# A change to a kernel

A Trainium2 kernel in raw Bass. Each change is traced through the code before it is run; then its result is given, and at the end why.

## The inputs

From the reference program:

~~~python
kernel_name = 'mk_flamingo_gated_d4_seqx_r4_1551c4'
~~~

The reference program's inputs, by name, type and shape:

~~~text
x: float32 [2, 1024, 256]
ctx_1024: float32 [2, 77, 256]
mask_BxS2_bf1: bool [2, 77]
g_xattn: float32 [4]
g_ffn: float32 [4]
L0_xattn_fm_w: float32 [16, 16]
L0_xattn_fm_b: float32 [16]
L0_xattn_fc_w: float32 [256, 512]
L0_xattn_fc_b: float32 [256]
L0_ffn_wg_red: float32 [16, 256]
L0_ffn_wg: float32 [8, 16]
L0_ffn_w1: float32 [8, 256, 1024]
L0_ffn_b1: float32 [8, 1024]
L0_ffn_w2: float32 [8, 1024, 256]
L0_ffn_b2: float32 [8, 256]
L1_xattn_W_lin: float32 [512, 256]
L1_xattn_b_lin: float32 [256]
L1_xattn_W_gate: float32 [512, 256]
L1_xattn_b_gate: float32 [256]
L1_ffn_gate_w: float32 [8, 256]
L1_ffn_w_gate: float32 [8, 256, 352]
L1_ffn_w_up: float32 [8, 256, 352]
L1_ffn_w_down: float32 [8, 352, 256]
L1_ffn_sw_gate: float32 [256, 352]
L1_ffn_sw_up: float32 [256, 352]
L1_ffn_sw_down: float32 [352, 256]
L1_ffn_shared_gate_w: float32 [1, 256]
L2_xattn_WQ: float32 [16, 256, 64]
L2_xattn_WK: float32 [16, 256, 64]
L2_xattn_WV: float32 [16, 256, 64]
L2_xattn_WO: float32 [1024, 256]
L2_ffn_w1: float32 [1024, 256]
L2_ffn_conv_w: float32 [1024, 1, 3]
L2_ffn_conv_b: float32 [1024]
L2_ffn_w2: float32 [256, 1024]
L3_xattn_g_x: float32 [256]
L3_xattn_b_x: float32 [256]
L3_xattn_g_l: float32 [256]
L3_xattn_b_l: float32 [256]
L3_xattn_Wq: float32 [256, 1024]
L3_xattn_Wkv: float32 [256, 2048]
L3_xattn_Wout: float32 [1024, 256]
L3_xattn_g_o: float32 [256]
L3_xattn_b_o: float32 [256]
L3_ffn_cn_w1: float32 [256, 256]
L3_ffn_cn_b1: float32 [256]
L3_ffn_cn_w2: float32 [256, 128]
L3_ffn_cn_b2: float32 [128]
L3_ffn_cn_w3: float32 [128, 64]
L3_ffn_cn_b3: float32 [64]
L3_ffn_cn_w4: float32 [64, 1]
L3_ffn_cn_b4: float32 [1]
L3_ffn_gc_w1: float32 [256, 128]
L3_ffn_gc_b1: float32 [128]
L3_ffn_gc_w2: float32 [128, 64]
L3_ffn_gc_b2: float32 [64]
L3_ffn_gc_w3: float32 [64, 1]
L3_ffn_gc_b3: float32 [1]
L3_ffn_adaptive_range: float32 [1]
~~~

## The kernel

This version passes the check below. Parts that the changes do not touch are left out, as marked.

~~~python
from contextlib import ExitStack
import numpy as np
import concourse.bass as bass
from concourse import mybir
F32 = mybir.dt.float32
BF16 = mybir.dt.bfloat16
U8 = mybir.dt.uint8
U32 = mybir.dt.uint32
ALU = mybir.AluOpType
ACT = mybir.ActivationFunctionType
AX = mybir.AxisListType
P = 128
B, S, D = 2, 1024, 256
# ... lines 14 to 18 left out
C = 77
# ... lines 20 to 44 left out
def build(nc, A, out, stages=ALL_STAGES):
    ctx = ExitStack()
    with ctx:
        def sb(name, shape, dt=F32):
            return ctx.enter_context(nc.sbuf_tensor(name, shape, dt))
        def sem(name):
            return ctx.enter_context(nc.semaphore(name))
        X = sb("x_res", [P, NT, D])
# ... lines 53 to 68 left out
        WE = sb("w_even", [P, 9216])
# ... lines 70 to 74 left out
        PS = ctx.enter_context(nc.psum_tensor("ps", [P, 8, 512], F32))
        def cut(region, at, *shape, rows=P, dt=F32):
            n = int(np.prod(shape))
            words = n if dt == F32 else n // 2
            v = region[0:rows, at:at + words]
            if dt != F32:
                v = v.bitcast(dt)
            if len(shape) == 2:
                v = v.rearrange("p (a b) -> p a b", a=shape[0])
            if len(shape) == 3:
                v = v.rearrange("p (a b c) -> p a b c", a=shape[0], b=shape[1])
            return v
        s0_bd = cut(WE, 0, 2, P)
        s0_fct = cut(WE, 256, NG, D)
        s0_kf = cut(WE, 1280, NG, B * C)
        s0_fcb = cut(WE, 1896, D)
        s0_sgr = cut(WE, 2152, P)
        s0_zb = cut(WE, 2280, 1)
# ... lines 93 to 98 left out
        s4_wk = cut(WE, 0, KD, H * DH)
        s4_wv = cut(WE, 2048, KD, H * DH)
        s4_wqt = cut(WE, 4096, 8, D)
        s4_wo = cut(WE, 6144, 8, D)
        s4_caus = cut(WE, 8192, GC)
# ... lines 104 to 110 left out
        s1_w = [(cut(r, at, KD, HID0), cut(r, at + 2048, HID0 // P, D)) for r, at in ((WO, 0), (WO, 4096), (WE, 0))]
# ... lines 112 to 146 left out
        es_i = cut(AR, RP + 880 + 9 * NSL, NSL).bitcast(U32)
        es_n = cut(AR, RP + 880 + 10 * NSL, NSL)
        es_t = cut(AR, RP + 880 + 11 * NSL, NSL).bitcast(U32)
        rid_p = cut(AR, RP + 880 + 13 * NSL, 1)
        es_pg = cut(AR, RP + 882 + 13 * NSL, NSL, 2)
        es_xg = cut(AR, RP + 882 + 15 * NSL, NSL, 2)
        row_no = cut(small, 140, 1)
        s3_y2 = cut(AR, 5120, NT, D)
        s2_w = cut(WE, 4096, 4, 512)
        s2_b = cut(WE, 6144, 512)
        s2_sq = cut(AR, 0, B, S, rows=C)
        s2_a = cut(AR, 2048, B, S, rows=C)
        s2_t = cut(AR, 4096, 2, 512, rows=C)
        s2_xp = cut(AR, 5120, 8, 512)
        s2_cw = cut(AR, 9216, B, 512, rows=C)
        s2_z = cut(AR, 10240, 2, 512)
        s2_hg = cut(AR, 11264, 2, 512)
        s2_d = cut(AR, 12288, 2, D)
        s2_n, s2_eps, s2_r = cut(small, 128, B, 4), cut(small, 136, 1), cut(small, 96, NT)
        otf = OT[:, :, :].rearrange("p c n -> p (c n)")
        s3_w = [(cut(r, at, KD, 2 * I1), cut(r, at + 1408, 3, D)) for r, at in ((WO, 0), (WO, 2176), (WO, 4352), (otf, 0))]
        s3_a = [cut(AR, 1536 * i, 3, 512) for i in range(2)]
        s3_s = cut(AR, 3072, 2, 512)
        s3_gw = cut(AR, 4096, KD, E1A)
        s5_w1 = cut(WO, 0, KD, HID2)
        s5_w2 = cut(WO, 2048, HID2 // P, D)
        s5_w2i = cut(WO, 5120, HID2 // P, D, dt=BF16)
        s5_y = [cut(AR, 8192 * b, HID2 // P, S) for b in range(B)]
        s5_q2f = [OT[:, i, :] for i in range(2)]
        s5_q2 = [OT[:, 2, 512 * i:512 * i + 512].bitcast(BF16) for i in range(2)]
        s5_q2t = [OT[:, 3, 512 * i:512 * i + 512].bitcast(BF16).rearrange("p (a b) -> p a b", a=HID2 // P) for i in range(2)]
        xnf = XNE[:, :, :].rearrange("p a b -> p (a b)")
        s5_cw = cut(small, 256, HID2 // P, 4)
        s5_n = cut(small, 288, 16)
        s5_nb, s5_mg = cut(small, 544, NT), cut(small, 560, 1)
        s5_am, s5_sc, s5_is = cut(small, 304, NT), cut(small, 320, NT), cut(small, 336, NT)
        s5_m2, s5_c2, s5_o2 = cut(small, 352, NT), cut(small, 368, NT), cut(small, 384, NT)
# ... lines 184 to 190 stand in the diff
        s6_pt = [[cut(AR, 4608 * i + 2304 * h, NKT, 2 * P) for h in range(2)] for i in range(2)]
        s6_ptc = [cut(AR, 4608 * i, 2, NKT * 2 * P)[0:C, :, 8 * 2 * P:NKT * 2 * P] for i in range(2)]
        s6_k = [cut(AR, 9216 + 1024 * i, S) for i in range(2)]
        s6_v = [cut(AR, 11264 + 1152 * i, NKT, P) for i in range(2)]
        s6_r = [cut(AR, 13568 + 256 * i, 2 * P) for i in range(2)]
        s6_rb = [cut(AR, 14080 + 256 * i, 4, DH) for i in range(2)]
        s6_z = [cut(AR, 14592 + 512 * i, 2, D) for i in range(2)]
        s6_cnt = cut(AR, 15616, KD, B * C)
        s6_mb = small[:, 568:568 + 40].bitcast(U8)[:, 0:B * C].rearrange("p (b c) -> p b c", b=B)
        s6_cn = cut(WO, 2048, B, D, rows=C)
        cx_st, cx_mv = cut(small, 448, B, 6, rows=C), cut(small, 460, B, 2, rows=C)
        cx_ve, cx_sd, cx_rs = cut(small, 464, B, rows=C), cut(small, 466, B, rows=C), cut(small, 468, B, rows=C)
        s6_ot = [cut(xnf, S * c, S) for c in range(4)] + [OT[:, c, :] for c in range(4)]
        s6_gb = cut(small, 400, 4, KD)
        s6_cm, s6_nm = cut(small, 420, 2, 2), cut(small, 424, 2, 2)
        s6_sm, s6_rc = cut(small, 428, 2, 4), cut(small, 436, 2, 4)
        psf = PS[:, :, :].rearrange("p a n -> p (a n)")
        s6_sc = [psf[:, 0:KV], psf[:, 5 * 512 - KV:5 * 512]]
        s6_main = [psf[:, 0:S], psf[:, 3 * 512:3 * 512 + S]]
        at2 = PS[:, 2, 0:C]
        s6_both = bass.AP(tensor=at2.tensor, offset=at2.offset, ap=[at2.ap[0], [512 - C, 2], [1, C]])
        s7_w1 = cut(WO, 0, KD, D)
        s7_w2 = cut(WO, 512, KD, P)
        s7_w3 = cut(WO, 768, 64)
        s7_w4 = cut(WO, 832, 1)
        s7_w4b = cut(WO, 840, P)
        s7_g1 = cut(WO, 1000, KD, P)
        s7_g2 = cut(WO, 1256, 64)
        s7_g3 = cut(WO, 1320, 1, rows=64)
        s7_g3b = cut(WO, 1328, P, rows=64)
        s7_b = cut(WO, 1500, 9)
        s7_b3 = cut(WO, 1512, 9)
        s7_o = XNT
        s7_h1 = cut(AR, 0, KD, T)
        s7_h2 = cut(AR, 4096, T)
        s7_h3 = cut(AR, 6144, 2, 512)
        s7_c = cut(AR, 8192, T)
# ... lines 228 to 235 left out
        yt_dram = {st: nc.dram_tensor(f"token_rows{st}", [SPARE + top * T, D], F32).ap() for st, top in ((1, 1), (3, 2))}
        vo_dram = nc.dram_tensor("vo_rows", [2, B, H, C, D], F32).ap()
        const_in, head_in = sem("const_in"), sem("head_in")
        x_in = [sem(f"rows{g}_in") for g in range(4)]
        ln_nb, ln_xa, fcb_sb, x0_b = sem("ln_nb"), sem("ln_xa"), sem("fcb_sb"), sem("x0_b")
        fct_in = sem("fct_in")
        stage_end = sem("stage_end")
        memset_done = sem("memset_done")
        dve_chain = sem("dve_chain")
        act_chain = sem("act_chain")
        wa_in = {s: sem(f"wa{s}_in") for s in (1, 3)}
        w_in = [sem(f"w{s}_in") for s in range(8)]
        ln_var, ln_std, ln_xn = sem("ln_var"), sem("ln_std"), sem("ln_xn")
        ln_tr, ln_fa, ln_fv = sem("ln_tr"), sem("ln_fa"), sem("ln_fv")
        prep_mm, prep_sb = sem("prep_mm"), sem("prep_sb")
        vo_mm, vo_sb, vo_in = sem("vo_mm"), sem("vo_sb"), sem("vo_in")
        vo_out = [sem(f"vo_out{u}") for u in range(4)]
        we_in = {(s, i): sem(f"we{s}_{i}_in") for s, i in ((3, 1),)}
        h0_m, h0_e = sem("h0_m"), sem("h0_e")
        at_s, at_sub, at_exp, at_p = sem("at_s"), sem("at_sub"), sem("at_exp"), sem("at_p")
        at_tr, at_pta, at_ptv, at_o, at_add = (sem("at_tr"), sem("at_pta"), sem("at_ptv"), sem("at_o"), sem("at_add"))
        gt_mm, gt_sb = sem("gt_mm"), sem("gt_sb")
        dn_mm, dn_add = sem("dn_mm"), sem("dn_add")
        op0_sb, gv_sb = sem("op0_sb"), sem("gv_sb")
        lg_mm, lg_sa, lg_sv, lg_tr, sg3 = sem("lg_mm"), sem("lg_sa"), sem("lg_sv"), sem("lg_tr"), sem("sg3")
        tot_sb, row_pos = sem("tot_sb"), sem("row_pos")
        x2_ss, x2_x, x2_n = sem("x2_ss"), sem("x2_x"), sem("x2_n")
        x2_d = sem("x2_d")
        gv_ss, gv_n = sem("gv_ss"), sem("gv_n")
        rt_e, rt_x = sem("rt_e"), sem("rt_x")
        tanh_done = sem("tanh_done")
        x2_mm, x2_act, x2_dve = sem("x2_mm"), sem("x2_act"), sem("x2_dve")
        g3_mm, g3_act, g3_dve = sem("g3_mm"), sem("g3_act"), sem("g3_dve")
        q5_q, q5_tr, q5_t = sem("q5_q"), sem("q5_tr"), sem("q5_t")
        h5_mm, h5_y0, h5_y1, h5_y = sem("h5_mm"), sem("h5_y0"), sem("h5_y1"), sem("h5_y")
        t5_tr, t5_c, t5_f, t5_q, t5_q2, t5_tr2, t5_q2t, t5_o, t5_add = (
            sem("t5_tr"), sem("t5_c"), sem("t5_f"), sem("t5_q"), sem("t5_q2"), sem("t5_tr2"), sem("t5_q2t"), sem("t5_o"), sem("t5_add"))
# ... lines 273 to 279 stand in the diff
        n7_mm, n7_act, n7_dve = sem("n7_mm"), sem("n7_act"), sem("n7_dve")
        out_done = sem("out_done")
        per, base = {}, {}
        s1n = SLOTS[1] if 1 in stages else 0
        left = {"ps_sel": s1n > 0, "ps_mm": 2 * (s1n > 0), "pos_sb": s1n > 0, "tx_mm": s1n, "tx_sb": s1n,
                "mu_mm": 8 * s1n, "mu_act": 8 * s1n, "mu_sb": 0, "md_mm": SUB * s1n, "md_sb": SUB * s1n}
        for nm, v in left.items():
            per[nm, 1] = per[nm, 3] = sem(nm)
            base[nm, 1], base[nm, 3] = 0, int(v)
        for nm, each in (("xs_in", 16), ("ys_out", 16 * SUB)):
            for i in range(2):
                per[nm, 1, i] = per[nm, 3, i] = sem(f"{nm}{i}")
                base[nm, 1, i], base[nm, 3, i] = 0, each * ((s1n + 1 - i) // 2)
        for i in range(max(WBUF.values())):
            turns = (s1n + WBUF[1] - 1 - i) // WBUF[1] if i < WBUF[1] else 0
            for nm, each in (("w1_in", 32), ("w2_in", 16)):
                per[nm, 1, i] = per[nm, 3, i] = sem(f"{nm}{i}")
                base[nm, 1, i], base[nm, 3, i] = 0, each * turns
        yg_in, yg_base = x_in, {1: 16, 3: 32}
        xs_out = {st: [sem(f"xs{st}_out{j}") for j in range(2)] for st in (1, 3)}
        zero_out, rid_mm, rid_sb = sem("zero_out"), sem("rid_mm"), sem("rid_sb")
        ends = {s: i + 1 for i, s in enumerate(stages)}
        def meet(eng, s):
            eng.drain().then_inc(stage_end, 1)
            eng.wait_ge(stage_end, 4 * ends[s])
        ln_no = {}
        n = 0
        for s in stages:
            ln_no[s] = n
            n += 1 if s not in (5, 6) else 2
        half_no = {s: i for i, s in enumerate(x for x in stages if x != 5)}
        xn_no, m = {}, 0
        for s in stages:
            xn_no[ln_no[s]] = m
            m += 1
        tr_no, n = {}, 0
        for s in stages:
# ... lines 317 to 531 left out
        def _(pe):
            def mm(o, lhsT, rhs, start=True, stop=True, **kw):
                return pe.matmul(o, lhsT, rhs, start=start, stop=stop, **kw)
# ... lines 535 to 587 left out
            def attention(s, score, fill=None):
                t0 = NT * at_no[s]
                SCR, region, VO = (WE, SC0, s0_vo) if s == 0 else (AR, SC4, s4_vo)
# ... lines 591 to 981 left out
                    last = pe.transpose(PS[:, bank, j * P:(j + 1) * P], XN[:, 4 * g + j, k * P:(k + 1) * P], ident[:, :])
                last.then_inc(ln_tr, 1)
            def stage6():
                tr = tr_no[6]
                pe.wait_ge(w_in[6], 16 * 7)
                pe.wait_ge(cn6_f, 1)
                pe.wait_ge(ln_fa, 4 * tr + 2)
                pe.wait_ge(ln_fv, 4 * tr + 2)
                def piece(n, j, bank):
                    b, c = divmod(n, 8)
                    kind, lo, hi = PIECES[j]
                    if kind != "v":
                        w = s6_wq if kind == "q" else s6_wk
                        for k in range(KD):
                            last = mm(PS[:, bank, 0:hi - lo], w[:, k, c * P:(c + 1) * P], XNT[:, k, b * S + lo:b * S + hi], start=(k == 0), stop=(k == 1))
                        return last
                    for i in range(lo, hi):
                        for k in range(KD):
                            lhs = XNT[:, k, b * S + i * P:b * S + (i + 1) * P] if i < 8 else s6_cnt[:, k, b * C:(b + 1) * C]
                            rows = P if i < 8 else C
                            last = mm(PS[0:rows, bank, (i - lo) * P:(i - lo + 1) * P], lhs, s6_wv[:, k, c * P:(c + 1) * P], start=(k == 0), stop=(k == 1))
                    if lo == 0:
                        for k in range(KD):
                            last = mm(PS[:, bank, 2 * P:2 * P + C], s6_wk[:, k, c * P:(c + 1) * P], s6_cnt[:, k, b * C:(b + 1) * C], start=(k == 0), stop=(k == 1))
                    return last
                def free_bank(key):
                    t = r6_no[key]
                    if t >= 3:
                        copied(pe, r6_keys[t - 3])
                    return r6_bank(key)
                def scores(u):
                    n, qt = divmod(u, 8)
                    if qt == 0 and n == 0:
                        pe.wait_ge(c6_sb, 8)
                    elif qt == 0:
                        copied(pe, ("w", n, 6))
                        copied(pe, ("w", n, 7))
# ... lines 1019 to 1030 stand in the diff
                    src = s6_p[u % 2][i // 2]
                    for j in range(4):
                        c0 = (i % 2) * 512 + j * P + (C if i >= 2 else 0)
                        last = pe.transpose(PS[:, bank, j * P:(j + 1) * P], src[:, c0:c0 + P], ident[:, :])
                    last.then_inc(r6_mm, 1)
                def ctx_turn(u):
                    pe.wait_ge(a6_p, 2 * u + 2)
                    bank = free_bank(("c", u))
                    pe.transpose(PS[0:C, bank, 0:P], s6_p[u % 2][0][:, S:KV], ident[:, :])
                    pe.transpose(PS[0:C, bank, P:2 * P], s6_p[u % 2][1][:, 0:C], ident[:, :]).then_inc(r6_mm, 1)
                def sums_turn(g):
                    pe.wait_ge(a6_rb, g + 1)
                    bank = free_bank(("r", g))
                    for i in range(2):
                        last = pe.transpose(PS[:, bank, i * P:(i + 1) * P], s6_rb[g % 2][:, 2 * i:2 * i + 2].rearrange("p h d -> p (h d)"), ident[:, :])
                    last.then_inc(r6_mm, 1)
                def weigh(g):
                    n = g // 4
                    copied(pe, ("p", 2 * g + 1, 1))
                    copied(pe, ("p", 2 * g + 1, 3))
                    bank = free_bank(("v", g))
                    for i in range(NKT):
                        rows = P if i < NKT - 1 else C
                        for h in range(2):
                            r = 64 * h
                            last = mm(PS[r:r + 64, bank, 0:2 * P], s6_v[n % 2][0:rows, i, r:r + 64], s6_pt[g % 2][h][0:rows, i], start=(i == 0), stop=(i == NKT - 1))
                    last.then_inc(r6_mm, 1)
                def project(g):
                    copied(pe, ("v", g))
                    bank = free_bank(("o", g))
                    for i in range(2):
                        q0 = 2 * P * (g % 4) + i * P
                        for c in range(8):
                            last = mm(PS[:, bank, i * D:(i + 1) * D], s6_ot[c][:, q0:q0 + P], s6_wout[:, c], start=(c == 0), stop=(c == 7))
                    last.then_inc(r6_mm, 1)
                for j in range(8):
                    piece(0, j, j).then_inc(c6_mm, 1)
# ... lines 1068 to 1199 left out
        def _(act):
            chain = [0]
            def link(ins):
                chain[0] += 1
                ins.then_inc(act_chain, 1)
                act.wait_ge(act_chain, chain[0])
# ... lines 1206 to 1209 left out
            def logits_copy(st, g):
                rows = E0 if st == 1 else E1A
                act.wait_ge(lg_mm, 4 * gt_no[st] + g + 1)
                act.activation(rt_lg[0:rows, g * 512:(g + 1) * 512], PS[0:rows, 2 * g, :], ACT.Copy).then_inc(lg_sa, 1)
            def layer_norm(s):
                row_scale(ln_no[s])
                act.wait_ge(ln_nb, half_no[s] + 1)
                for g, tiles in enumerate(((8, 9, 10, 11), (12, 13), (14, 15), ())):
# ... lines 1218 to 1222 left out
                    act.activation(XNT[:, 0, g * 512:(g + 1) * 512], PS[:, 2 * g, :], ACT.Copy).then_inc(ln_fa, 1)
                if s in (1, 3):
                    logits_copy(s, 2)
            def attention(s, ahead=None, behind=None):
                t0 = NT * at_no[s]
                SCR, region = (WE, SC0) if s == 0 else (AR, SC4)
                pr = cut(SCR, region, 3, HC)
                pt = cut(SCR, region + 3 * HC, 2, NF * P)
                for t in range(NT + 2):
# ... lines 1232 to 1253 left out
                    if t >= 2:
# ... lines 1255 to 1258 left out
                        act.activation(pt[:, u % 2, 0:8 * P], PS[:, 4:6, :].rearrange("p a n -> p (a n)"), ACT.Copy).then_inc(at_pta, 1)
            def stage0():
# ... lines 1261 to 1272 left out
                for i in range(2, 8):
                    act.wait_ge(vo_mm, 9 + i)
                    act.activation(vo_t[:, 0:2, i], PS[0:C, i, :].rearrange("p (a d) -> p a d", a=2), ACT.Copy).then_inc(vo_sb, 1)
# ... lines 1276 to 1288 left out
                def behind(t):
# ... lines 1290 to 1292 left out
                    if t == 2:
                        for v in range(8):
                            h, i = divmod(v, 4)
                            act.wait_ge(vo_mm, 16 + 8 * h + 5 + i)
                            act.activation(vo_t[:, 2 + h, i:8:4], PS[0:C, 4 + i, :].rearrange("p (a d) -> p a d", a=2), ACT.Copy).then_inc(vo_sb, 1)
# ... lines 1298 to 1300 left out
            def context4():
                for n in range(16):
                    act.wait_ge(prep_mm, KT + n + 1)
                    act.activation((s4_kt, s4_vt)[n % 2][:, n // 2], PS[:, n % 8, 0:B * C], ACT.Copy).then_inc((prep_sb, vo_sb)[n % 2], 1)
                for u in range(B * H):
                    h, kc = divmod(u, KD)
                    act.wait_ge(prep_mm, KT + 16 + u + 1)
                    act.activation(s4_mk[:, :, kc, h * C:(h + 1) * C], PS[:, u % 4, 0:B * C].rearrange("p (b c) -> p b c", b=B), ACT.Copy).then_inc(prep_sb, 1)
                    act.wait_ge(vo_mm, B * H + u + 1)
                    act.activation(vo_t[:, u // 8, u % 8], PS[0:C, 4 + u % 4, 0:D], ACT.Copy).then_inc(prep_sb, 1)
# ... lines 1311 to 1313 left out
            def stage1():
# ... lines 1315 to 1318 left out
                act.activation(s1_rwt.rearrange("p (a n) -> p a n", a=4), PS[0:E0, 0:4, :], ACT.Copy).then_inc(gt_sb, 1)
# ... lines 1320 to 1349 left out
            def stage2():
                layer_norm(2)
                def tenth(u):
# ... lines 1353 to 1355 left out
                    act.activation(s2_t[:, u % 2], PS[0:C, u, :], ACT.Copy, scale=0.1).then_inc(x2_act, 1)
# ... lines 1357 to 1359 left out
                def rows_part(t):
# ... lines 1361 to 1363 left out
                    act.activation(s2_xp[:, t % 8], PS[:, 4 + t % 4, :], ACT.Copy).then_inc(x2_x, 1)
# ... lines 1365 to 1383 left out
            def stage5():
# ... lines 1385 to 1392 left out
                def rows_copy(t):
                    act.wait_ge(q5_tr, t + 1)
                    act.activation(XNT[:, :, t * P:(t + 1) * P], PS[:, 6 + t % 2, 0:D].rearrange("p (k n) -> p k n", k=KD), ACT.Copy).then_inc(q5_t, 1)
# ... lines 1396 to 1421 left out
                for i in range(NT + 3):
# ... lines 1423 to 1431 left out
                    if 1 <= i <= NT:
# ... lines 1433 to 1436 left out
                        act.activation(s5_q2[u % 2], s5_q2f[u % 2], ACT.Copy, bias=-MAGIC).then_inc(t5_q2, 1)
                    if 2 <= i < NT + 2:
                        u = i - 2
                        act.wait_ge(t5_tr2, u + 1)
                        if u >= 2:
                            act.wait_ge(t5_o, u - 1)
                        act.activation(s5_q2t[u % 2], PS[:, 6, :].bitcast(BF16).rearrange("p (a b) -> p a b", a=HID2 // P), ACT.Copy).then_inc(t5_q2t, 1)
                    if i < 8:
                        silu(8 + i)
                    if i == 9:
                        act.activation(sqrt_cell, ones[:, 0:1], ACT.Sqrt)
                    if i == NT - 1:
                        act.wait_ge(ln_var, ln_no[6] + 1)
                        act.activation(lnsd[:, 0:8], lnve[:, 0:8], ACT.Sqrt).then_inc(ln_std, 1)
                    if i == NT + 1:
                        act.wait_ge(w_in[6], 16 * 7)
                        act.wait_ge(cn6_tr, 1)
                        for k in range(KD):
                            last = act.activation(s6_cnt[:, k], PS[:, 4, k * B * C:(k + 1) * B * C], ACT.Identity,
                                                  bias=s6_gb[:, 1, k:k + 1], scale=s6_gb[:, 0, k:k + 1])
                        last.then_inc(cn6_f, 1)
                for g in range(2):
                    act.wait_ge(ln_tr, 8 * tr_no[6] + 2 * g + 1)
                    rows_copy6(g, 2 - 2 * g)
            def rows_copy6(g, bank):
                act.activation(XNT[:, 0, g * 512:(g + 1) * 512], PS[:, bank, :], ACT.Identity, bias=s6_gb[:, 3, 0:1], scale=s6_gb[:, 2, 0:1]).then_inc(ln_fa, 1)
            def stage6():
                tr = tr_no[6]
                act.wait_ge(w_in[6], 16 * 7)
                act.wait_ge(ln_var, ln_no[6] + 2)
                act.activation(lnsd[:, 8:NT], lnve[:, 8:NT], ACT.Sqrt).then_inc(ln_std, 1)
                act.wait_ge(ln_nb, half_no[6] + 1)
                def piece(n, j, bank):
                    kind, lo, hi = PIECES[j]
                    if kind == "q":
                        return act.activation(s6_q[n % 2][:, lo:hi], PS[:, bank, :], ACT.Copy, scale=DH ** -0.5)
                    full = min(hi, 8) - lo
                    last = act.activation(s6_v[n % 2][:, lo:lo + full].rearrange("p a n -> p (a n)"), PS[:, bank, 0:full * P], ACT.Copy)
# ... lines 1475 to 1484 stand in the diff
                    return r6_bank(key)
                for j in range(0, 8, 2):
                    if j < 4:
                        for t in range(8 + 2 * j, 12 + 2 * j):
                            act.activation(XN[:, t, :], X[:, t, :], ACT.Identity, bias=ln_bias[:, t:t + 1], scale=lnrs[:, t:t + 1]).then_inc(ln_xa, 1)
                    act.wait_ge(c6_mm, j + 1)
                    piece(0, j, j).then_inc(c6_sb, 1)
                for u in range(NU + 5):
                    even = u % 2 == 0
                    n, j = u // 8 + 1, u % 8
                    if 1 <= u <= NU:
                        v = u - 1
                        g, c0 = v // 2, (v % 2) * P
                        for i in range(2):
                            bank = filled(("p", v, i))
                            act.activation(s6_pt[g % 2][0][:, 4 * i:4 * i + 4, c0:c0 + P], PS[:, bank, :].rearrange("p (a n) -> p a n", a=4), ACT.Copy).then_inc(r6_act, 1)
                    if u < NU:
                        g = u // 2
                        if u == 0:
                            for i in range(2):
                                act.wait_ge(ln_tr, 8 * tr + 5 + i)
                                rows_copy6(2 + i, 5 + i)
                        if u >= 2:
                            act.wait_ge(r6_mm, r6_no["p", u - 2, 3] + 1)
                        for h in range(2):
                            act.wait_ge(a6_mx, 2 * u + h + 1)
                            act.activation(s6_p[u % 2][h][:, 0:KV], s6_sc[h], ACT.Exp, bias=s6_nm[:, u % 2, h:h + 1],
                                           accum_out=s6_sm[:, g % 2, 2 * (u % 2) + h:2 * (u % 2) + h + 1]).then_inc(a6_p, 1)
                            if h == 0 and even and n < 16:
                                piece(n, j, filled(("w", n, j))).then_inc(r6_act, 1)
                    if even and 2 <= u <= NU:
                        g = (u - 2) // 2
                        bank = filled(("r", g))
                        act.activation(s6_r[g % 2], PS[:, bank, 0:2 * P], ACT.Copy).then_inc(r6_act, 1)
                    if even and u >= 4 and (u // 2 - 2) % 32 >= 28:
                        g = u // 2 - 2
                        t = 8 * (g // 32) + 2 * (g % 4)
                        copied(act, ("o", g))
                        act.activation(lnsd[:, t:t + 2], lnve[:, t:t + 2], ACT.Sqrt).then_inc(o6_sd, 1)
            def stage7():
# ... lines 1525 to 1528 left out
                def rows_copy(g):
                    act.wait_ge(ln_tr, 8 * tr_no[7] + 2 * g + 1)
                    act.activation(XNT[:, 0, g * 512:(g + 1) * 512], PS[:, 2 * g, :], ACT.Copy).then_inc(ln_fa, 1)
# ... lines 1532 to 1579 left out
                        layer1(s + 1, 2)
                        layer1(s + 1, 3)
            todo = {0: stage0, 1: stage1, 2: stage2, 3: stage3, 4: stage4, 5: stage5, 6: stage6, 7: stage7}
            for s in stages:
                todo[s]()
                meet(act, s)
        @block.gpsimd
        def _(pool):
            pool.memset(zero[:, :], 0.0).then_inc(memset_done, 1)
            pool.wait_ge(memset_done, 1)
            pool.wait_ge(fcb_sb, 1)
            pool.wait_ge(ln_xn, NT)
            pool.wait_ge(ln_xa, 8)
            pool.tensor_tensor(X[:, :, :], X[:, :, :], s0_fcb.unsqueeze(1).broadcast_to([P, NT, D]), ALU.add).then_inc(x0_b, 1)
            pool.wait_ge(vo_in, 64)
            zeroed = [st for st in (1, 3) if st in stages]
            for st in zeroed:
                n = SLOTS[st] * SUB
                pool.dma_start(xs_dram[st].rearrange("(p a) d -> p a d", p=P), zero[:, :].unsqueeze(1).broadcast_to([P, n, DX])).then_inc(zero_out, 16)
            def expert_tiles(st):
                top = 1 if st == 1 else 2
                pool.wait_ge(zero_out, 16 * len(zeroed))
                for j in range(top):
                    pool.wait_ge(row_pos, gt_no[st] + j + 1)
                    if j == 1:
                        pool.wait_ge(xs_out[st][0], 16 * NT)
                        pool.tensor_scalar(row_id, row_id, float(T), None, ALU.add).then_inc(rid_sb, 1)
                        pool.tensor_copy(row_gate, rt1[1]).then_inc(rid_sb, 1)
                        pool.wait_ge(rid_sb, 3)
                    for t in range(NT):
                        pool.indirect_dma_start(xs_dram[st], bass.IndirectOffsetOnAxis(ap=pos_i[:, j, t:t + 1], axis=0), XNE[:, t, :], None)\
                            .then_inc(xs_out[st][j], 16)
                for i in range(SLOTS[st]):
                    pool.wait_ge(per["md_sb", st], base["md_sb", st] + SUB * (i + 1))
                    pool.indirect_dma_start(yt_dram[st], bass.IndirectOffsetOnAxis(ap=es_t[:, i:i + 1], axis=0), mx_y[st][i % 2][:, 0], None)\
                        .then_inc(per["ys_out", st, i % 2], 16)
            for s in stages:
# ... lines 1617 to 1623 stand in the diff
                    pool.tensor_tensor(X[:, :, :], X[:, :, :], s6_gob[:, 1].unsqueeze(1).broadcast_to([P, NT, D]), ALU.add).then_inc(x6_b, 1)
                meet(pool, s)
        @block.vector
        def _(dve):
            chain = [0]
            def link(ins):
                chain[0] += 1
                ins.then_inc(dve_chain, 1)
                dve.wait_ge(dve_chain, chain[0])
            def layer_norm(s):
                n, tr = ln_no[s], tr_no[s]
                for t in range(NT):
                    last = dve.bn_aggr(lnmv[:, t, :], lnst[:, t, :])
                link(last)
                dve.tensor_scalar(lnve[:, :], lnmv[:, :, 1], EPS_LN, None, ALU.add).then_inc(ln_var, 1)
                dve.wait_ge(ln_std, n + 1)
                link(dve.reciprocal(lnrs[:, :], lnsd[:, :]))
                dve.scalar_tensor_tensor(out=ln_bias, in0=lnmv[:, :, 0], scalar=-1.0, in1=lnrs[:, :], op0=ALU.mult, op1=ALU.mult).then_inc(ln_nb, 1)
                for t in range(8):
                    dve.tensor_scalar(XN[:, t, :], X[:, t, :], lnmv[:, t, 0:1], lnrs[:, t:t + 1], ALU.subtract, ALU.mult).then_inc(ln_xn, 2)
                for g in range(4):
                    dve.wait_ge(ln_tr, 8 * tr + 2 * g + 2)
                    dve.tensor_copy(XNT[:, 1, g * 512:(g + 1) * 512], PS[:, 2 * g + 1, :]).then_inc(ln_fv, 1)
                    if s in (1, 3) and g >= 2:
                        v, rows = 2 * g - 3, E0 if s == 1 else E1A
                        dve.wait_ge(lg_mm, 4 * gt_no[s] + v + 1)
                        dve.tensor_copy(rt_lg[0:rows, v * 512:(v + 1) * 512], PS[0:rows, 2 * v, :]).then_inc(lg_sv, 1)
            def router_weights(t):
                if t == 13:
                    dve.wait_ge(wa_in[1], 16 * 2)
                    link(dve.tensor_tensor(s1_wgsq, s1_wg, s1_wg, ALU.mult))
                    dve.tensor_reduce(s1_wgn[:, 0:1], s1_wgsq, AX.X, ALU.add).then_inc(gv_ss, 1)
                elif t == NT + 1:
                    dve.wait_ge(gv_n, 1)
                    link(dve.tensor_scalar(s1_wgn[:, 2:3], s1_wgn[:, 1:2], 1e-4, None, ALU.max))
                    link(dve.reciprocal(s1_wgn[:, 3:4], s1_wgn[:, 2:3]))
                    dve.tensor_scalar(s1_wgu, s1_wg, s1_wgn[:, 3:4], None, ALU.mult).then_inc(gv_sb, 1)
# ... lines 1661 to 1668 left out
            def most(t, j0, j1):
                dve.wait_ge(at_s, t + 1)
                dve.tensor_reduce(s0_nm[:, t % 2, j0:j1], PS[:, j0:j1, 0:GC].rearrange("p j (g c) -> p j g c", g=4),
                                  AX.X, ALU.max, negate=True).then_inc(h0_m, 1)
            def attention(s, gate, fill=None):
                t0 = NT * at_no[s]
                SCR, region = (WE, SC0) if s == 0 else (AR, SC4)
                pr = cut(SCR, region, 3, HC)
                pt = cut(SCR, region + 3 * HC, 2, NF * P)
                for t in range(NT + 4):
# ... lines 1679 to 1695 left out
                    if t < NT and s == 0:
# ... lines 1697 to 1702 left out
                        link(dve.tensor_reduce(nm, sc, AX.X, ALU.max))
                        if t >= 3:
                            dve.wait_ge(at_tr, t - 2)
                        dve.tensor_tensor(pr[:, t % 3].rearrange("p (g j c) -> p j g c", g=4, j=4)[:, 0:n], sc,
                                          nm.unsqueeze(3).broadcast_to([P, n, 4, C]), ALU.subtract).then_inc(at_sub, 1)
                        if t == 0:
                            fill()
                    elif t < NT:
# ... lines 1711 to 1713 left out
                        link(dve.tensor_reduce(at_max[:, q].rearrange("p (g h) -> p g h", g=4), sc, AX.X, ALU.max))
                        if t >= 3:
                            dve.wait_ge(at_tr, t0 + t - 2)
                        dve.tensor_tensor(pr[:, t % 3].rearrange("p (g h c) -> p g h c", g=4, h=4), sc,
                                          at_max[:, q].rearrange("p (g h) -> p g h", g=4).unsqueeze(3).broadcast_to([P, 4, 4, C]),
# ... lines 1719 to 1726 left out
                    if 1 <= t <= NT:
# ... lines 1728 to 1730 left out
                        if s == 0:
                            n = 1 if u >= WHOLE else 4
                            dve.wait_ge(at_exp, u + 1)
                            link(dve.tensor_reduce(at_sum[:, q].rearrange("p (g j) -> p g j", g=4)[:, :, 0:n],
                                                   hc.rearrange("p (g j) c -> p g j c", g=4)[:, :, 0:n], AX.X, ALU.add))
                            if u >= WHOLE:
                                dve.wait_ge(h0_e, u - WHOLE + 1)
                        else:
                            dve.wait_ge(at_exp, t0 + u + 1)
                            link(dve.tensor_reduce(at_sum[:, q], hc, AX.X, ALU.add))
                        link(dve.reciprocal(at_rec[:, q], at_sum[:, q]))
                        dve.tensor_tensor(hc, hc, at_rec[:, q].unsqueeze(2).broadcast_to([P, H, C]), ALU.mult).then_inc(at_p, 1)
# ... lines 1743 to 1747 left out
            def whole_numbers(t):
                w1 = s5_w1.rearrange("p k n -> p (k n)")
                w2, w2i = s5_w2.rearrange("p k n -> p (k n)"), s5_w2i.rearrange("p k n -> p (k n)")
                if t == 1:
                    dve.wait_ge(w_in[5], 16 * 3)
                    dve.memset(s5_mg, MAGIC)
                    dve.tensor_reduce(s5_n[:, 0:1], w1, AX.X, ALU.add, apply_absolute_value=True)
                elif t == 2:
                    dve.tensor_reduce(s5_n[:, 1:2], w2, AX.X, ALU.add, apply_absolute_value=True).then_inc(q5_n, 1)
# ... lines 1757 to 1828 left out
            def first_max(v, o, m, key):
                link(dve.tensor_reduce(m, v, AX.X, ALU.max))
                link(dve.tensor_tensor(o, v, m.unsqueeze(2).broadcast_to([P, NT, 8]), ALU.is_equal))
                link(dve.tensor_tensor(o, o, rt_io[:, 0:8].unsqueeze(1).broadcast_to([P, NT, 8]), ALU.mult))
                link(dve.tensor_reduce(key, o, AX.X, ALU.max))
                link(dve.tensor_tensor(o, o, key.unsqueeze(2).broadcast_to([P, NT, 8]), ALU.is_equal))
            def probs(logits, n):
                v = rt[1][:, :, 0:8]
                link(dve.tensor_reduce(rt1[0], logits, AX.X, ALU.max))
                dve.tensor_tensor(v, logits, rt1[0].unsqueeze(2).broadcast_to([P, NT, 8]), ALU.subtract).then_inc(rt_x, 1)
                dve.wait_ge(rt_e, n)
                link(dve.tensor_reduce(rt1[1], v, AX.X, ALU.add))
                link(dve.reciprocal(rt1[2], rt1[1]))
                link(dve.tensor_tensor(v, v, rt1[2].unsqueeze(2).broadcast_to([P, NT, 8]), ALU.mult))
# ... lines 1843 to 1851 left out
            def places(st, sels, between=None):
# ... lines 1853 to 1863 left out
                link(dve.tensor_tensor(rk, PS[:, 4, 0:P].rearrange("p (t e) -> p t e", e=8), ex8[5].unsqueeze(1).broadcast_to([P, NT, 8]), ALU.add))
                if between:
                    between()
                for j, sel in enumerate(sels):
                    link(dve.tensor_tensor(tmp8, rk, sel, ALU.mult))
                    link(dve.tensor_reduce(pos_f[:, j], tmp8, AX.X, ALU.add))
# ... lines 1870 to 1873 left out
                link(dve.tensor_tensor(es_m, end.unsqueeze(1).broadcast_to([P, NSL, 8]), es_n.unsqueeze(2).broadcast_to([P, NSL, 8]), ALU.is_le))
                link(dve.tensor_reduce(es_f, es_m, AX.X, ALU.add))
# ... lines 1876 to 1919 left out
            def stage1():
                layer_norm(1)
                dve.wait_ge(wa_in[1], 16 * 6)
                link(dve.tensor_reduce(same_e, ident[:, :].rearrange("p (t e) -> p e t", e=8), AX.X, ALU.add))
                link(dve.tensor_tensor(tile_m, up_tri.rearrange("p (t e) -> p t e", e=8)[:, :, 0:1].broadcast_to([P, NT, 8]),
                                       same_e.unsqueeze(1).broadcast_to([P, NT, 8]), ALU.mult))
# ... lines 1926 to 1932 left out
                dve.tensor_tensor(rt[7][:, :, 0:E0], rt[2][:, :, 0:E0], rt1[3].unsqueeze(2).broadcast_to([P, NT, 8]), ALU.mult).then_inc(gt_sb, 1)
# ... lines 1934 to 2021 left out
            def stage5():
# ... lines 2023 to 2028 left out
                def scales(g):
                    a, z = 4 * g, 4 * g + 4
                    dve.wait_ge(ln_xn, NT * xn_no[n] + z)
                    link(dve.tensor_reduce(s5_am[:, a:z], XN[:, a:z, :], AX.X, ALU.max, apply_absolute_value=True))
# ... lines 2033 to 2062 left out
                for i in range(NT + 4):
# ... lines 2064 to 2071 left out
                    if i < NT:
# ... lines 2073 to 2075 left out
                        link(dve.tensor_reduce(s5_m2[:, i:i + 1], ps, AX.X, ALU.max, apply_absolute_value=True))
# ... lines 2077 to 2108 left out
            def stage6():
# ... lines 2110 to 2112 left out
                link(dve.tensor_copy(s6_mk, s6_mb))
                dve.tensor_scalar(s6_mk, s6_mk, -1.0, -NEG, ALU.add, ALU.mult)
# ... lines 2115 to 2117 left out
                dve.tensor_scalar(s6_gob, s6_gob, tg[:, 3:4], None, ALU.mult).then_inc(g6_sb, 1)
                def piece(n, j, bank):
                    kind, lo, hi = PIECES[j]
                    if kind == "q":
                        return dve.tensor_scalar(s6_q[n % 2][:, lo:hi], PS[:, bank, :], DH ** -0.5, None, ALU.mult)
                    return dve.tensor_copy(s6_k[n % 2][:, lo:hi], PS[:, bank, 0:hi - lo])
# ... lines 2124 to 2128 left out
                    bank = filled(("o", g))
                    for i in range(2):
                        last = dve.bn_stats(lnst[:, t + i, :], PS[:, bank, i * D:(i + 1) * D])
                    link(last)
                    for i in range(2):
                        last = dve.bn_aggr(lnmv[:, t + i, :], lnst[:, t + i, :])
                    link(last)
                    dve.tensor_scalar(lnve[:, t:t + 2], lnmv[:, t:t + 2, 1], EPS_LN, None, ALU.add)
                    for i in range(2):
                        last = dve.scalar_tensor_tensor(out=s6_z[g % 2][:, i], in0=PS[:, bank, i * D:(i + 1) * D], scalar=lnmv[:, t + i, 0:1],
                                                        in1=s6_gob[:, 0], op0=ALU.subtract, op1=ALU.mult)
                    last.then_inc(r6_dve, 1)
                def added(g):
                    t = 8 * (g // 32) + 2 * (g % 4)
                    no = 4 * (g // 32) + g % 32 - 27
                    dve.wait_ge(x6_b, 1)
                    dve.wait_ge(o6_sd, no)
                    link(dve.reciprocal(lnrs[:, t:t + 2], lnsd[:, t:t + 2]))
                    for i in range(2):
                        last = dve.scalar_tensor_tensor(out=X[:, t + i, :], in0=s6_z[g % 2][:, i], scalar=lnrs[:, t + i:t + i + 1], in1=X[:, t + i, :],
                                                        op0=ALU.mult, op1=ALU.add)
                    link(last)
                    for i in range(2):
                        last = dve.bn_stats(lnst[:, t + i, :], X[:, t + i, :])
                    if g == NU // 2 - 1:
                        link(last)
                for j in range(1, 8, 2):
                    dve.wait_ge(c6_mm, j + 1)
                    piece(0, j, j).then_inc(c6_sb, 1)
                for u in range(NU + 6):
                    even = u % 2 == 0
                    n, j = u // 8 + 1, u % 8
                    if even and 2 <= u <= NU:
                        g = (u - 2) // 2
                        dve.wait_ge(a6_p, 4 * g + 4)
                        link(dve.reciprocal(s6_rc[:, g % 2], s6_sm[:, g % 2]))
                        if g >= 2:
# ... lines 2166 to 2178 stand in the diff
                            dve.wait_ge(ln_tr, 8 * tr + 7 + i)
                            rows_copy6(2 + i, 7 - 2 * i)
                    if even and n < 16:
                        piece(n, j + 1, filled(("w", n, j + 1))).then_inc(r6_dve, 1)
                    if not even and 3 <= u < NU + 3:
                        g = (u - 3) // 2
                        c = (g // 4) % 8
                        q0 = 2 * P * (g % 4)
                        bank = filled(("v", g))
                        copied(dve, ("r", g))
                        dve.tensor_tensor(s6_ot[c][:, q0:q0 + 2 * P], PS[:, bank, 0:2 * P], s6_r[g % 2], ALU.mult).then_inc(r6_dve, 1)
                    if 1 <= u <= NU:
                        v = u - 1
                        g, c0 = v // 2, (v % 2) * P
                        bank = filled(("c", v))
                        dve.tensor_copy(s6_ptc[g % 2][:, :, c0:c0 + P], PS[0:C, bank, 0:2 * P].rearrange("p (h n) -> p h n", h=2)).then_inc(r6_dve, 1)
                        for i in (2, 3):
                            bank = filled(("p", v, i))
                            dve.tensor_copy(s6_pt[g % 2][1][:, 4 * (i - 2):4 * (i - 2) + 4, c0:c0 + P], PS[:, bank, :].rearrange("p (a n) -> p a n", a=4)).then_inc(r6_dve, 1)
                    if even and u >= 4 and (u // 2 - 2) % 32 >= 28:
                        normed(u // 2 - 2)
                    if not even and u >= 5 and ((u - 1) // 2 - 2) % 32 >= 28:
                        added((u - 1) // 2 - 2)
            def stage7():
                n, tr = ln_no[7], tr_no[7]
                for t in range(NT):
                    last = dve.bn_aggr(lnmv[:, t, :], lnst[:, t, :])
                link(last)
                dve.tensor_scalar(lnve[:, :], lnmv[:, :, 1], EPS_LN, None, ALU.add).then_inc(ln_var, 1)
                dve.wait_ge(ln_std, n + 1)
                link(dve.reciprocal(lnrs[:, :], lnsd[:, :]))
                dve.scalar_tensor_tensor(out=ln_bias, in0=lnmv[:, :, 0], scalar=-1.0, in1=lnrs[:, :], op0=ALU.mult, op1=ALU.mult).then_inc(ln_nb, 1)
                for t in range(8):
                    dve.tensor_scalar(XN[:, t, :], X[:, t, :], lnmv[:, t, 0:1], lnrs[:, t:t + 1], ALU.subtract, ALU.mult).then_inc(ln_xn, 1)
                for g in range(4):
                    dve.wait_ge(ln_tr, 8 * tr + 2 * g + 2)
                    dve.tensor_copy(XNT[:, 1, g * 512:(g + 1) * 512], PS[:, 2 * g + 1, :]).then_inc(ln_fv, 1)
# ... lines 2216 to 2218 left out
                link(dve.tensor_reduce(s7_mean, XNT[:, :, :].rearrange("p k (b n) -> p k b n", b=B), AX.X, ALU.add))
# ... lines 2220 to 2336 left out
~~~

## The check

Each version is built for the chip and then run in the instruction-level simulator with its race detector on. The run must end, and the outputs must be finite and agree with the reference within bounds. A version can fail by a data race, a semaphore race, a deadlock, NaN or inf, wrong values, a read of memory that it has not written, or a refusal by the build. The simulator fills memory that was never written with NaN and refuses most reads of bytes that still belong to an earlier tile.

## Change 1, to the kernel above

~~~diff
--- before.py
+++ after.py
@@ -184,7 +184,7 @@
         s6_wout = cut(WE, 0, 8, D)
         s6_wq, s6_wk, s6_wv = (cut(WE, 2048 * (i + 1), KD, 8 * P) for i in range(3))
         s6_gob = cut(WE, 8192, 2, D)
-        s6_kx = [cut(WE, 8704 + 154 * i, 2, C) for i in range(2)]
+        s6_kx = [cut(WE, 8704 + C * i, C) for i in range(2)]
         s6_mk = cut(WE, 9012, B, C)
         s6_p = [[cut(WO, 1536 + 1104 * (2 * i + h), 1104) for h in range(2)] for i in range(2)]
         s6_q = [cut(WO, 5952 + 1024 * i, S) for i in range(2)]
@@ -273,7 +273,7 @@
         c6_mm, c6_sb = sem("c6_mm"), sem("c6_sb")
         a6_s, a6_mx, a6_p, a6_rb, o6_sd = sem("a6_s"), sem("a6_mx"), sem("a6_p"), sem("a6_rb"), sem("o6_sd")
         r6_mm, r6_act, r6_dve = sem("r6_mm"), sem("r6_act"), sem("r6_dve")
-        z6_in, g6_sb, x6_b = sem("z6_in"), sem("g6_sb"), sem("x6_b")
+        g6_sb, x6_b = sem("g6_sb"), sem("x6_b")
         q5_n, q5_s, q5_w, q5_b, q5_f = sem("q5_n"), sem("q5_s"), sem("q5_w"), sem("q5_b"), sem("q5_f")
         cn6_x, cn6_tr, cn6_f = sem("cn6_x"), sem("cn6_tr"), sem("cn6_f")
         m7, gc7_mm, gc7, f7_tr, f7_add = sem("m7"), sem("gc7_mm"), sem("gc7"), sem("f7_tr"), sem("f7_add")
@@ -1019,12 +1019,18 @@
                     if u:
                         pe.wait_ge(a6_p, 2 * u)
                     q0 = qt * P
-                    mm(s6_both, s6_q[n % 2][:, q0:q0 + P], s6_kx[n % 2]).then_inc(a6_s, 1)
-                    for i in range(2):
-                        for h in range(2):
-                            r = 64 * h
-                            last = mm(PS[:, 3 * h + i, :], s6_q[n % 2][r:r + 64, q0:q0 + P], s6_k[n % 2][r:r + 64, i * 512:(i + 1) * 512])
-                    last.then_inc(a6_s, 1)
+                    def main(h, i):
+                        r = 64 * h
+                        return mm(PS[:, 3 * h + i, :], s6_q[n % 2][r:r + 64, q0:q0 + P], s6_k[n % 2][r:r + 64, i * 512:(i + 1) * 512])
+                    def context(h):
+                        r = 64 * h
+                        return mm(PS[:, 2, (512 - C) * h:(512 - C) * h + C], s6_q[n % 2][r:r + 64, q0:q0 + P], s6_kx[n % 2][r:r + 64])
+                    context(1)
+                    main(0, 0)
+                    main(1, 0)
+                    main(0, 1)
+                    main(1, 1).then_inc(a6_s, 1)
+                    context(0).then_inc(a6_s, 1)
                 def p_turn(u, i):
                     pe.wait_ge(a6_p, 2 * u + (1 if i < 2 else 2))
                     bank = free_bank(("p", u, i))
@@ -1475,10 +1481,7 @@
                     if hi == NKT:
                         last = act.activation(s6_v[n % 2][0:C, 8], PS[0:C, bank, full * P:full * P + P], ACT.Copy)
                     if lo == 0:
-                        if n < 2:
-                            act.wait_ge(z6_in, 1)
-                        act.activation(s6_kx[n % 2][0:64, 0], PS[0:64, bank, 2 * P:2 * P + C], ACT.Copy)
-                        last = act.activation(s6_kx[n % 2][64:P, 1], PS[64:P, bank, 2 * P:2 * P + C], ACT.Copy)
+                        last = act.activation(s6_kx[n % 2], PS[:, bank, 2 * P:2 * P + C], ACT.Copy)
                     return last
                 def filled(key):
                     act.wait_ge(r6_mm, r6_no[key] + 1)
@@ -1617,7 +1620,6 @@
                 if s in (1, 3):
                     expert_tiles(s)
                 if s == 6:
-                    pool.memset(WE[:, 8704:9012], 0.0).then_inc(z6_in, 1)
                     pool.wait_ge(g6_sb, 1)
                     pool.wait_ge(ln_xn, NT * (xn_no[ln_no[6]] + 1))
                     pool.wait_ge(ln_xa, 8 * half_no[6] + 8)
@@ -2166,13 +2168,13 @@
                             dve.wait_ge(r6_mm, r6_no["r", g - 2] + 1)
                         dve.tensor_copy(s6_rb[g % 2], s6_rc[:, g % 2].unsqueeze(2).broadcast_to([P, 4, DH])).then_inc(a6_rb, 1)
                     if u < NU:
-                        dve.wait_ge(a6_s, 2 * u + 1)
-                        link(dve.tensor_tensor(s6_both, s6_both, s6_mk[:, u // 64].unsqueeze(1).broadcast_to([P, 2, C]), ALU.add))
-                        dve.tensor_reduce(s6_cm[:, u % 2], s6_both, AX.X, ALU.max, negate=True)
                         dve.wait_ge(a6_s, 2 * u + 2)
+                        dve.tensor_tensor(s6_both, s6_both, s6_mk[:, u // 64].unsqueeze(1).broadcast_to([P, 2, C]), ALU.add)
                         for h in range(2):
                             m = s6_nm[:, u % 2, h:h + 1]
                             link(dve.tensor_reduce(m, s6_main[h], AX.X, ALU.max, negate=True))
+                            if h == 0:
+                                link(dve.tensor_reduce(s6_cm[:, u % 2], s6_both, AX.X, ALU.max, negate=True))
                             dve.tensor_tensor(m, m, s6_cm[:, u % 2, h:h + 1], ALU.min).then_inc(a6_mx, 1)
                     if u == 0:
                         for i in range(2):
~~~

### Trace

**Step 1. The hunks.**
- H1: `s6_kx[i]` shrinks from [P, 2, 77] at WE 8704+154i to [P, 77] at WE 8704+77i.
- H2: semaphore `z6_in` is dropped.
- H3 (TensorE, `scores`): the K=128 matmul into `s6_both` becomes two K=64 matmuls into bank 2. New order: context(1), main(0,0), main(1,0), main(0,1), main(1,1) with `a6_s`+1, context(0) with `a6_s`+1.
- H4 (ScalarE, `piece`): the `z6_in` wait goes; two half copies become one 128-partition copy into `s6_kx[n % 2]`.
- H5 (GpSimd): the memset of WE 8704:9012 goes.
- H6 (VectorE): the wait on `a6_s` 2u+1 goes; the mask add loses `link`; the `s6_cm` reduce moves into h == 0, with `link`.

**Step 2. H1, H2, H5: space and removed waits.** `s6_kx[0]` is words 8704..8780, `s6_kx[1]` is 8781..8857; `s6_mk` starts at 9012 and `s6_gob` ends at 8704. No overlap. The three uses of `z6_in` in the diff go together; the left-out lines cannot be searched. Did the `z6_in` wait also order the copy after earlier users of those bytes? `s4_caus` starts at 8192, but ScalarE enters stage 6 only through `meet`, which drains all four engines of the earlier stages.

**Step 3. H4: who writes `s6_kx`?** TensorE writes `PS[:, bank, 2 * P:2 * P + C]` on all 128 partitions when `lo == 0`; ScalarE copies [128, 77] to [128, 77], fp32, PSUM to SBUF, legal. Every byte that context(h) reads is written, so the zero fill has no reader left. For n = 0 TensorE waits `c6_sb` 8; for later n it calls `copied(pe, ("w", n, 6))` and 7, whose body is left out. Overwrite at n = 2 of slot 0 occurs during u = 8..15, while scores read slot 1; the piece follows `a6_mx` 2u+1, which follows the last slot-0 scores at u = 7.

**Step 4. H3: operands and values.** context(0): out `PS[:, 2, 0:77]`, lhsT `s6_q[0:64, q0:q0+128]`, rhs `s6_kx[0:64]`. context(1): out columns 435..511, both operands at partitions 64..127. `s6_both` has ap step 435, count 2, so it names the same two ranges. `s6_sc[0]` is psf 0..1100 (KV = S + C by `S:KV`), ending at bank 2 column 76; `s6_sc[1]` starts at 2560−1101 = 1459 = bank 2 column 435. The old product against the block-diagonal operand gave the same sums. Both have start=True: the Trainium skill, PSUM — Partial Sum Buffer, states that `first_mm` clears bits and not data, so context(1)'s result survives context(0).

**Step 5. H3: semaphore counts.** Two increments per u remain: 1, 2 at u = 0; 127, 128 at u = 63; last value twice the unit count. VectorE waits 2u+2, met by context(0). The Trainium skill, TensorE: Matmul & The Clock Gate, states that matmuls end in program order, so that increment covers all six. TensorE at u waits `a6_p` 2u, after both Exp reads of u−1, before context(1) rewrites bank 2. No cycle is added.

**Step 6. H3: two row tiles in bank 2?** context(1) uses array rows 64..127, context(0) rows 0..63; both write bank 2, all four quadrants, 77 columns each. The PSUM page states that different row tiles may not access one bank at the same time and that software must synchronise them; disjoint columns do not help. No `pe.wait_ge` lies between them. What lies between: main(0,0) and main(0,1) run on rows 0..63, each 512 columns, and main(1,0), main(1,1) on rows 64..127. context(0) can stream only after main(0,1) frees its rows, and context(1) ends before main(0,0) ends by program order. So in time the two are apart by two long matmuls, but only queue order and row occupancy separate them, no semaphore. The mains use banks 0, 1, 3, 4, one row tile per bank. Across trips, context(0) of u and context(1) of u+1 are split by the `a6_p` wait. This stays open as a possible bank conflict.

**Step 7. H6: mask add without `link`.** The add writes `s6_both` in place with no increment. Next on VectorE at h = 0: `link(dve.tensor_reduce(m, s6_main[0], ...))`, reading banks 0–1, independent of the add. It increments `dve_chain` and the engine waits on it. Then the reduce of `s6_both` reads the add's result. Is that read ordered? The wait is on a later instruction of the same in-order engine; the Trainium skill, VectorE: DVE Perf Modes, states that a semaphore or one intervening DVE op removes the stale read, and both are present here. The add takes one PSUM tensor, `s6_mk` from SBUF, as permitted.

**Step 8. H6: `s6_cm` and `m`.** h = 0: reduce m (linked), reduce `s6_cm[:, u % 2]` (linked), then min reads both. h = 1: reduce m linked, min reads `s6_cm[:, u % 2, 1]` written two links earlier. The overwrite of `s6_cm` at u+2 follows many linked VectorE instructions after the min of u. `a6_mx` still rises 2 per u: 1, 2 at u = 0.

**Step 9. VectorE against ScalarE in bank 2.** Exp h = 0 waits `a6_mx` 2u+1 and reads banks 0, 1, 2. All VectorE accesses to bank 2 (add, `s6_cm` reduce) precede that increment, the reduce by a link. Meanwhile VectorE h = 1 reads `s6_main[1]`, banks 3–4. Exp h = 1 waits 2u+2. Had the `s6_cm` reduce sat at h = 1 it would collide; `if h == 0` closes that.

**Step 10. VectorE against TensorE.** Bank 2 is touched by VectorE only after 2u+2, when no score matmul is in flight. The turns use `r6_bank`, left out, unchanged by the diff. At u = 0 earlier readers of bank 2 are covered by the `c6_sb` 8 wait.

**Step 11. Weighing.** Space, first writes, values, counts and the VectorE chain close on printed lines. One place remains: step 6, two row tiles writing bank 2 with four matmuls but no semaphore between them. The hardware rule asks for software synchronisation, and none is printed; the spacing rests on timing inside the array, which a race check by ordering edges need not credit. No other fault precedes it. The forecast is a PSUM bank conflict between context(1) and context(0) at u = 0, with a pass as the alternative if queue order across the mains counts.

Verdict before the run: it fails with a data race (chance of passing: 42 in 100).

### Result

The version failed with a data race.

~~~text
PsumBankConflict: PSUM bank conflict (core 0): PE WRITE(ps) and the earlier PE WRITE(ps) both use PSUM bank 2, partitions 0-31, and nothing orders them: the earlier instruction is PE instruction #3399 and engine PE is only synchronized with PE instructions through #3398. PSUM collision: two Tensor Engine matmuls from different row tiles (stationary operands at SBUF partitions 64 and 0, tiling mode 64x128) write the same PSUM bank quadrant (partitions 0-127 and 0-127) without ordering. The PE array runs different row tiles of one tiling mode concurrently; on trn2 this is NRT error 1004 (PSUM_COLLISION) at 4 or more fp32 columns per matmul and silently wrong sums at 1-2 columns.
Prior Instruction I-6590 :  PE Matmult wait:S[c6_sb]>=8 out=[dt.float32@ps_set+1459:[[4096, 128], [1, 77]]] in=[dt.float32@w_even_set+598528:[[9216, 64], [1, 77]], dt.float32@w_odd_set+530240:[[8192, 64], [1, 128]]] start_tensor_calc=True stop_tensor_calc=True tile_size=(64, 128) tile_position=(64, 0) 
Current Instruction I-6595 :  PE Matmult out=[dt.float32@ps_set+1024:[[4096, 128], [1, 77]]] in=[dt.float32@w_even_set+8704:[[9216, 64], [1, 77]], dt.float32@w_odd_set+5952:[[8192, 64], [1, 128]]] start_tensor_calc=True stop_tensor_calc=True tile_size=(64, 128) tile_position=(0, 0)  update:S[a6_s]++1
~~~

## Trying a fix

Step 6 found this: I-6590 is `context(1)` at ps 1459, row tile 64, and I-6595 is `context(0)` at ps 1024, row tile 0, both in bank 2. TensorE is synchronized through #3398, not #3399. Its own wait for `context(1)` must precede `context(0)`.

~~~diff
--- before.py
+++ after.py
@@ -1026,9 +1026,10 @@
                         r = 64 * h
                         return mm(PS[:, 2, (512 - C) * h:(512 - C) * h + C], s6_q[n % 2][r:r + 64, q0:q0 + P], s6_kx[n % 2][r:r + 64])
-                    context(1)
+                    context(1).then_inc(a6_s, 1)
                     main(0, 0)
                     main(1, 0)
                     main(0, 1)
-                    main(1, 1).then_inc(a6_s, 1)
+                    main(1, 1)
+                    pe.wait_ge(a6_s, 2 * u + 1)
                     context(0).then_inc(a6_s, 1)
                 def p_turn(u, i):
~~~

At entry `a6_s` is 2u. Only `context(1)` can raise it to 2u+1, so the wait proves that write done before `context(0)` starts; the mains do not depend on the wait. `context(0)` raises it to 2u+2 after all six matmuls, which VectorE awaits. The later increment follows the new wait, so no semaphore race or cycle appears. The remaining risk is a hidden fault, chiefly the unlinked mask add, though a linked reduce stands before its reader. Chance of passing: 88 in 100.

The patched version passed the check.

The run confirms that `pe.wait_ge(a6_s, 2 * u + 1)` supplies the missing order and that the counts still meet VectorE's wait for 2u+2. The patch cures the fault (the patched version was not run on a chip). It gives up only issuing `context(0)` before `context(1)` has completed; the four `main` calls stay between them. No run tested the other hunks alone. The printed lines show no second place to mend.

## Why change 1 failed

The deciding rule is in the Trainium skill, PSUM — Partial Sum Buffer: software must synchronise different row tiles that write one bank, and disjoint columns do not help. Before the change one 128-row matmul wrote both ranges of `s6_both`, so no such pair existed.

Harm on a chip is unclear (not run). Matmuls start and end in program order, and four 512-column matmuls lie between the pair; the error needs the two writes to overlap in time.

The trace in hindsight. Step 6 decided it. The result settles step 11's doubt: the checker gives no credit to queue order across the four `main` matmuls. Step 6's claim that the two writes are apart in time is neither confirmed nor refuted (not run on a chip). Steps 2, 3 and 10 rested on left-out lines (other uses of `z6_in`, the body of `copied`, `r6_bank`). The patched version keeps the diff's lines that those steps treat, and the VectorE chain of steps 7 to 9, unchanged, and it passed.

To carry over. When a 128-row matmul is split into matmuls whose operands start at different partitions, list the PSUM bank each one writes. Any two row tiles of one tiling mode that write the same PSUM bank quadrant need an explicit drain between them or a TensorE wait that can only be met after the earlier one has completed, directly or through another engine as with `a6_p` across trips, even with disjoint columns and other matmuls issued between them.
